# A change to a kernel

A Trainium2 kernel in raw Bass. Each change is traced through the code before it is run; then its result is given, and at the end why.

## The inputs

The reference program's inputs, by name, type and shape:

~~~text
L0_attn_hidden: float32 [16, 256, 128]
L0_attn_W_ctrl: float32 [128, 864]
L0_attn_b_ctrl: float32 [864]
L0_attn_W_block: float32 [64, 2, 2]
L0_attn_qconv_w: float32 [128, 4]
L0_attn_kconv_w: float32 [128, 4]
L0_attn_vconv_w: float32 [128, 4]
L0_attn_rms_m_w: float32 [8]
L0_attn_rms_v_w: float32 [128]
L0_attn_W_out: float32 [256, 128]
L0_attn_b_out: float32 [128]
L0_ffn_w_gate: float32 [352, 128]
L0_ffn_w_up: float32 [352, 128]
L0_ffn_w_down: float32 [128, 352]
~~~

## The kernel

This version passes the check below. Parts that the changes do not touch are left out, as marked.

~~~python
import concourse.bass as bass
from concourse import mybir
from contextlib import ExitStack
NB, NT, D = 16, 256, 128
NH, HD = 16, 8
F = 352
TAPS = 4
BACK = TAPS - 1
# ... lines 9 to 15 stand in the diff
NG = NTOK // 128
QB = 16
HH = 8
LO = D // HH
# ... lines 20 to 26 left out
KPAIRS = 8
PREP = 14
# ... lines 29 to 31 left out
DONE0 = {"xnt": 1, "k": 2, "ab": 3, "v": 4, "ang": 5, "gates": 6, "cand": 7, "q": 8, "rot": 10}
EVAC = {"xnt": 1, "q": 2, "k": 3, "ang": 4, "v": 5, "cand": 6, "gates": 7, "ab": 8}
EVAC0 = {"xnt": 1, "k": 2, "ab": 3, "v": 4, "ang": 5, "cand": 6, "gates": 7, "q": 9}
# ... lines 35 to 40 stand in the diff
    ALU, ACT, AX = mybir.AluOpType, mybir.ActivationFunctionType, mybir.AxisListType
    MUL, ADD, SUB = ALU.mult, ALU.add, ALU.subtract
    with ExitStack() as ctx:
        def sb(name, shape):
            return ctx.enter_context(nc.sbuf_tensor(name, shape, fp32))
        def bank(name):
# ... lines 47 to 51 left out
        ident = sb("ident", [128, 128])
# ... lines 53 to 56 left out
        W_UG, W_ANG, W_CAND, W_Q, W_AB, W_OG = 0, 128, 256, 384, 768, 800
# ... lines 58 to 72 left out
        HID = [sb(f"HID{p}", [128, NG * F]) for p in range(2)]
        HM = sb("HM", [128, NG * F])
        wq_src = HID[1][:, 0:NWQ]
        setup = sb("PQ", [128, NM * LO * (2 * HD + 1)])
        PQ = [setup[:, 0:NM * LO * (HD + 1)].rearrange("q (m l i) -> q m l i", m=NM, l=LO),
# ... lines 78 to 85 left out
        X = sb("X", [128, NG, 128])
        XR = sb("XR", [128, NG, 128])
        XN = [sb(f"XN{p}", [128, NG, 128]) for p in range(2)]
# ... lines 89 to 92 left out
        XH, XM = sb("XH", [128, 512]), sb("XM", [128, 512])
# ... lines 94 to 97 left out
        HQT = [sb(f"HQT{i}", [128, 3, 128]) for i in range(2)]
# ... lines 99 to 104 left out
        XNT = [sb(f"XNT{p}", [128, NB, CT]) for p in range(2)]
        XC = sb("XC", [128, NB, BACK + CT])
# ... lines 107 to 110 left out
        OC = sb("OC", [128, 2, NTOK])
# ... lines 112 to 117 left out
        KK = [sb(f"KK{p}", [128, NM, 4, LO]) for p in range(2)]
# ... lines 119 to 124 left out
        S = sb("S", [128, 2 * NM + 1, 2, HD, HD])
# ... lines 126 to 128 left out
        R = sb("R", [128, 2, NM, LO])
        RS = sb("RS", [128, 2 * NM * LO])
# ... lines 131 to 133 left out
        PJ = [bank("PJ0"), bank("PJ1")]
        GATE_B, UP_B, T_B, O_B, K_B, D_B = (bank(n) for n in ("GATE_B", "UP_B", "T_B", "O_B", "K_B", "D_B"))
        VV = T_B[:, 400:400 + NG]
        HALF_SUMS = (GATE_B[:, 0:256], UP_B[:, 0:256])
        SPREAD = (T_B, GATE_B, UP_B)
        SS = GATE_B[:, F:F + 4 * CT]
        RM = T_B[:, 0:4 * NM]
        KB = K_B[:, :].rearrange("q (m v l) -> q m v l", v=4, l=LO)
        OP = D_B[:, 0:256].rearrange("q (x n) -> q x n", x=2)
        PD = D_B[:, 256:256 + 2 * LO].rearrange("q (l x) -> q l x", x=2)
# ... lines 144 to 151 left out
        vo_st, ov_in = sem("vec_stored"), sem("vec_outs_loaded")
        zqk_st, zv_st, z_st = sem("qk_stored"), sem("v_stored"), sem("rest_stored")
        names = ("q_odd q0_sq q0_ss q0_st k0_ri prep0 prepq ln_mean ln_var n_high ln_stats ln_aggr ln_std ln_rstd xn_ready pj_done pj_evac f_evac n_ready f_ready sc_ready "
                 "rc_done sq_ready ss_ready st_ready ri_ready prepb cq_ready reads_early rotated prod pred delta outer decay state gs "
                 "vprod vec vec_out kb vr_set reads rd_red rsq rms_sum rms_sd rms_inv vsq fin_m fin_v vsd vinv v2 sm outsum out_ready "
                 "qxd xoff qxp hoff xq_tr xqt gu sg hmul qhd qhp ht_tr ht dn gl gg og gt lastsum last_ready r_copy late_odd xc last_sq last_sum early_red fin_half").split()
        s = {n: sem(n) for n in names}
        block = ctx.enter_context(nc.Block())
        def num(ch):
            return 2 * ch[0] + ch[1]
        def move(ch, d):
# ... lines 163 to 175 left out
        def has(c, d):
            return c is None or 0 <= c + d < NC
# ... lines 178 to 191 left out
        def reads_bank(bank, m0=0, m1=NM):
            return bank[:, :].rearrange("q (x m l) -> q x m l", x=2, l=LO)[:, :, m0:m1, :]
# ... lines 194 to 219 left out
        def done(c, what):
# ... lines 221 to 330 left out
        def _(sp):
# ... lines 332 to 501 left out
            def after():
                last = (NC // 2 - 1, 1)
# ... lines 504 to 511 left out
        def _(pool):
# ... lines 513 to 558 left out
            def reads_odd(ch):
# ... lines 560 to 562 left out
                if past(2 * c):
                    pool.wait_ge(s["rd_red"], 2 * c)
                reads_times(ch, 1, 0, NM, NM * p + 1)
            def reads_even(ch):
# ... lines 567 to 569 left out
                own_delta(ch, 0, NM, s["reads"], 1)
            def early_reads(ch, m0, m1):
                c, p = num(ch), ch[1]
                pool.wait_ge(s["state"], NM * c + m1)
                pool.wait_ge(s["q_odd"], c + 1)
                pool.wait_ge(s["rd_red"], 2 * c)
                reads_times(ch, 1, m0, m1, NM * p + 1 + m0, s["reads_early"])
                reads_times(ch, 0, m0, m1, NM * p + m0, s["reads_early"])
                own_delta(ch, m0, m1, s["reads_early"], 1)
            def late_even(ch):
                c, p = num(ch), ch[1]
                pool.wait_ge(s["state"], NM * c + NM - 1)
                reads_times(ch, 0, EARLY, NM, NM * p + EARLY)
                pool.wait_ge(s["delta"], NM * c + NM)
                own_delta(ch, EARLY, NM, s["reads"], 3)
# ... lines 585 to 592 stand in the diff
                    g.tensor_tensor(RO[p][:, :, x:CT:2].rearrange("q (h j) m -> q m h j", j=HD),
                                    R[:, x].rearrange("q m (h j) -> q m h j", j=HD),
                                    bcast(rq[:, x * 32:x * 32 + 32].rearrange("q (m h) -> q m h", h=2), 3, HD),
                                    MUL).then_inc(s["reads"], 1)
# ... lines 597 to 609 left out
            def rotations(ch):
                c = num(ch)
                pool.wait_ge(s["pj_evac"], evacuated(c, "gates"))
                pool.wait_ge(s["f_evac"], 2 * c + 2)
                g.tensor_tensor(ZR[:, :, 0:2, :], ZR[:, :, 0:2, :], bcast(UPD[:, :].rearrange("q (b t) -> q b t", t=CT), 2, 2), MUL)\
                    .then_inc(s["rotated"], 1)
            def gates(ch):
                (k, p), c = ch, num(ch)
                pool.wait_ge(s["gl"], c + 1)
# ... lines 619 to 621 left out
                g.tensor_tensor(GG[p][:, :], GL[:, :], GT[p][:, :], MUL).then_inc(s["gg"], 1)
# ... lines 623 to 743 left out
            def after():
                last = (NC // 2 - 1, 1)
# ... lines 746 to 749 left out
        def _(act):
# ... lines 751 to 790 left out
            def ln_normal(ch):
# ... lines 792 to 797 left out
                for t in range(NG):
                    a.activation(XN[p][:, t, :], X[:, t, :], ACT.Identity, bias=ln_sd[p][:, t, 2:3],
                                 scale=ln_sd[p][:, t, 1:2]).then_inc(s["xn_ready"], 1)
# ... lines 801 to 812 left out
            def copy_xnt(ch):
                (k, p), c = ch, num(ch)
                act.wait_ge(s["pj_done"], XN1_DONE if c == 1 else done(c, "xnt"))
                src = (T_B if c == 1 else PJ[0])[:, :].rearrange("q (b t) -> q b t", t=CT)
# ... lines 817 to 823 left out
            def evac_qkv(ch, n, first=False):
# ... lines 825 to 833 left out
                src = (O_B if c == 0 and n == 0 else PJ[1 if c == 0 else (1, 0, 0)[n]])[:, :].rearrange("q (b t) -> q b t", t=CT)
# ... lines 835 to 862 left out
            def evac_gates(ch):
# ... lines 864 to 870 left out
                src = PJ[1 if c == 0 else 0][:, :]
# ... lines 872 to 879 left out
            def out_gate(ch):
                (k, p), c = ch, num(ch)
                act.wait_ge(s["og"], c + 1)
                if past(c - 1):
                    act.wait_ge(s["gg"], c - 1)
                a.activation(GT[p][:, :], O_B[:, :], ACT.Sigmoid).then_inc(s["gt"], 1)
            def squares(ch):
# ... lines 887 to 915 left out
            def norms_sqrt(ch):
# ... lines 917 to 919 left out
                if c > 1:
                    act.wait_ge(s["prepb"], PREP * (c - 1) + 1)
# ... lines 922 to 924 left out
            def queries_odd(ch):
                c, p = num(ch), ch[1]
                act.wait_ge(*relaid(lb_qk, c))
                if past(c - 1):
                    act.wait_ge(s["reads"], 6 * (c - 2) + 4)
                a.activation(Q[p][:, 1].rearrange("q m (h i) -> q h i m", i=HD), heads(odd(LB[p], 0)), ACT.Copy).then_inc(s["q_odd"], 1)
            def evac_rotations(ch):
                c = num(ch)
                if past(c):
                    act.wait_ge(z_st, 16 * c)
# ... lines 935 to 940 stand in the diff
                if past(NG * c):
                    act.wait_ge(s["gu"], NG * c)
                a.activation(XQT[:, :], T_B[:, :], ACT.Copy).then_inc(s["xqt"], 1)
            def silu_gate(ch, t):
                c = num(ch)
                act.wait_ge(s["gu"], NG * c + t + 1)
                if past(NG * c + t - 1):
                    act.wait_ge(s["hmul"], NG * c + t - 1)
                a.activation(SG[t % 2][:, :], GATE_B[:, 0:F], ACT.Silu).then_inc(s["sg"], 1)
            def copy_ht(ch, t):
                c = num(ch)
                act.wait_ge(s["ht_tr"], NG * c + t + 1)
                if past(NG * c + t - 1):
                    act.wait_ge(s["dn"], NG * c + t - 1)
                a.activation(HQT[t % 2][:, 0:2, :], T_B[:, 0:256].rearrange("q (n d) -> q n d", d=128), ACT.Copy)
                a.activation(HQT[t % 2][0:F - 256, 2, :], T_B[0:F - 256, 256:384], ACT.Copy).then_inc(s["ht"], 1)
            def silu_down(ch):
                c = num(ch)
                act.wait_ge(s["dn"], NG * c + NG)
                if past(c):
                    act.wait_ge(s["gg"], c)
                a.activation(GL[:, :], O_B[:, :], ACT.Silu).then_inc(s["gl"], 1)
            def reads_square(ch):
                c = num(ch)
                act.wait_ge(s["rd_red"], 2 * c + 2)
# ... lines 966 to 985 stand in the diff
                if past(6 * c):
                    act.wait_ge(s["reads"], 6 * c)
                a.activation(rq[:, :], RM, ACT.Sqrt).then_inc(s["rms_sd"], 1)
            def last_sqrt():
                act.wait_ge(s["last_sum"], 2)
                a.activation(rq[:, :], rq[:, :], ACT.Sqrt).then_inc(s["rms_sd"], 1)
            def vec_square(ch):
                (k, p), c = ch, num(ch)
                act.wait_ge(ov_in, 16 * c + 16)
                if c < NC - 1:
                    act.wait_ge(s["sm"], c + 1)
                else:
                    act.wait_ge(s["rc_done"], NC)
                a.activation(vec_tile(c)[:, :], OC[:, 1, :], ACT.Square, scale=D ** -0.5).then_inc(s["vsq"], 1)
# ... lines 1000 to 1003 left out
            def vec_scale(ch):
                c = num(ch)
                act.wait_ge(s["vinv"], c + 1)
                for t in range(NG):
                    ins = a.activation(vec_tile(c)[:, t * 128:(t + 1) * 128], vec_bank(c)[:, t * 128:(t + 1) * 128], ACT.Copy,
                                       scale=v_s[:, 1, t:t + 1])
                ins.then_inc(s["v2"], 1)
# ... lines 1011 to 1043 left out
            def body(ch, c):
# ... lines 1045 to 1158 left out
                elif c < NC - 1:
# ... lines 1160 to 1166 left out
                    silu_gate(ch, 1)
                    x_offset(nxt)
                    if has(c, 2):
                        evac_qkv(nxt2, 0)
                    silu_gate(ch, 2)
                    if has(c, 2):
                        evac_qkv(nxt2, 1)
                        evac_ang(nxt2)
                        angle_round(nxt2)
                    silu_gate(ch, 3)
# ... lines 1177 to 1192 stand in the diff
                    reads_sqrt(prv)
                    if has(c, 2):
                        squares(nxt2)
                    queries_odd(nxt)
                    h_offset(ch)
                    if has(c, 2):
                        norms_sqrt(nxt2)
                    if has(c, -2):
                        vec_scale(prv2)
                    if has(c, 3):
                        ln_normal(nxt3)
                    copy_xqt(nxt)
                    if has(c, 2):
# ... lines 1206 to 1214 stand in the diff
                    silu_gate(ch, 3)
                    for t in range(NG):
                        copy_ht(prv, t)
# ... lines 1218 to 1224 stand in the diff
                        copy_ht(ch, t)
# ... lines 1226 to 1234 stand in the diff
                vec_square(last)
                vec_sqrt(last)
                vec_scale(last)
                store_out(act, last, range(2))
# ... lines 1239 to 1241 left out
        def _(dve):
            v = nc.vector
            def ln_stats(ch):
                (k, p), c = ch, num(ch)
                dve.wait_ge(x_in, 64 * c + 64)
                for t in range(NG):
                    v.bn_stats(ln_st[p][:, t, :], X[:, t, :]).then_inc(s["ln_stats"], 1)
# ... lines 1249 to 1286 left out
            def h_mul(ch, t):
                c = num(ch)
                dve.wait_ge(s["sg"], NG * c + t + 1)
                if past(NG * (c - 1)):
                    dve.wait_ge(s["ht_tr"], NG * (c - 1))
                v.tensor_tensor(HID[ch[1]][:, t * F:(t + 1) * F], SG[t % 2][:, :], up_bank(c, t)[:, 0:F], MUL).then_inc(s["hmul"], 1)
# ... lines 1293 to 1299 left out
            def query_dots():
                dve.wait_ge(s["prepq"], 1)
                v.tensor_reduce(CQ[:, 1].rearrange("q h m -> q m h"), PR[:, 1].rearrange("q m (h i) -> q m h i", i=HD), AX.X, ADD)\
                    .then_inc(s["cq_ready"], 1)
            def pair_dots(ch):
                c = num(ch)
                dve.wait_ge(s["prepb"], PREP * c + 3)
                if past(PREP * (c - 1) + 6):
                    dve.wait_ge(s["prepb"], PREP * (c - 1) + 6)
                v.tensor_reduce(CQ[:, :, :, :].rearrange("q x h m -> q x m h"),
                                PR[:, :, :, :].rearrange("q x m (h i) -> q x m h i", i=HD), AX.X, ADD)\
                    .then_inc(s["cq_ready"], 1)
            def angle_round(ch):
                c = num(ch)
                dve.wait_ge(s["pj_evac"], evacuated(c, "ang"))
# ... lines 1315 to 1327 stand in the diff
                dve.wait_ge(s["q_odd"], c + 1)
                dve.wait_ge(s["rd_red"], 2 * c)
                v.tensor_tensor(PQ[1][:, EARLY:NM, :, 0:HD].rearrange("q m (h j) i -> q (m h) j i", j=HD),
                                S[:, NM * p + 1 + EARLY:NM * p + 1 + NM].rearrange("q m h j i -> q (m h) j i"),
                                bcast(Q[p][:, 1, EARLY:NM, :].rearrange("q m (h i) -> q (m h) i", i=HD), 2, HD), MUL)\
                    .then_inc(s["late_odd"], 1)
            def late_reduce(ch, x):
                c = num(ch)
                if x:
                    dve.wait_ge(s["late_odd"], 1)
                else:
                    dve.wait_ge(s["reads"], 6 * c + 4)
                v.tensor_reduce(R[:, x, EARLY:NM, :].rearrange("q m l -> q (m l)"),
                                PQ[x][:, EARLY:NM, :, :].rearrange("q m l i -> q (m l) i"), AX.X, ADD).then_inc(s["rd_red"], 1)
            def reads_inv(ch):
                c = num(ch)
                dve.wait_ge(s["rms_sd"], c + 1)
                v.reciprocal(rq[:, :], rq[:, :]).then_inc(s["rms_inv"], 1)
            def reads_norm_last(ch):
# ... lines 1347 to 1349 left out
                for x in range(2):
                    v.tensor_tensor(RO[p][:, :, x:CT:2].rearrange("q (h j) m -> q m h j", j=HD),
                                    R[:, x].rearrange("q m (h j) -> q m h j", j=HD),
                                    bcast(rq[:, x * 32:x * 32 + 32].rearrange("q (m h) -> q m h", h=2), 3, HD),
                                    MUL).then_inc(s["reads"], 1)
# ... lines 1355 to 1366 stand in the diff
                dve.wait_ge(s["st_ready"], c + 1)
                v.tensor_tensor(sums, sums, q_sq[c % 3][:, :, :].rearrange("q h (m x) -> q x m h", x=2), ADD)\
                    .then_inc(s["last_sum"], 1)
            def ln_normal(ch):
                (k, p), c = ch, num(ch)
                dve.wait_ge(s["ln_rstd"], 2 * c + 2)
                for t in range(NG):
                    v.tensor_scalar(XN[p][:, t, :], X[:, t, :], ln_sd[p][:, t, 1:2], ln_sd[p][:, t, 2:3], MUL, ADD)\
# ... lines 1375 to 1379 left out
            def final_sum(ch):
# ... lines 1381 to 1384 left out
                v.tensor_tensor(sum_tile(c)[:, :], sums_bank(c)[:, :], vec_tile(c)[:, :], ADD).then_inc(s["sm"], 1)
            def gate_vec_last(ch):
# ... lines 1387 to 1389 left out
                dve.wait_ge(s["gg"], c + 1)
                v.tensor_tensor(t, t, GG[ch[1]][:, :], MUL).then_inc(s["lastsum"], 1)
                dve.wait_ge(xr_in, 64 * c + 64)
                dve.wait_ge(s["lastsum"], 1)
                v.tensor_tensor(t, t, residual_tile(c).rearrange("q g d -> q (g d)"), ADD).then_inc(s["lastsum"], 1)
# ... lines 1395 to 1400 left out
                v.tensor_tensor(t, HALF_SUMS[n], GG[ch[1]][:, half], MUL).then_inc(s["lastsum"], 1)
                dve.wait_ge(s["lastsum"], 3 + n)
                v.tensor_tensor(t, t, vec_tile(c)[:, half], ADD).then_inc(s["last_ready"], 1)
# ... lines 1404 to 1424 left out
            def load_keys(ch, m):
                p, n = ch[1], NM * num(ch) + m
                if past(n):
                    dve.wait_ge(s["outer"], n)
                v.tensor_copy(KB, KK[p][:, m:m + KPAIRS, :, :]).then_inc(s["kb"], 1)
# ... lines 1430 to 1437 left out
            def pair_step(ch, m, fill):
# ... lines 1439 to 1446 left out
                def vec(place):
                    if place in places:
                        t, part = places[place]
# ... lines 1450 to 1463 left out
                v.tensor_reduce(PD.rearrange("q l x -> q x l"), MP[:, :, :, :, :].rearrange("q x h j i -> q x (h j) i"),
                                AX.X, ADD).then_inc(s["pred"], 1)
# ... lines 1466 to 1471 left out
                v.tensor_tensor(OP.rearrange("q x (h j i) -> q x h j i", j=HD, i=HD),
                                bcast(keys[:, 2:4, :].rearrange("q x (h i) -> q x h i", i=HD), 3, HD),
                                bcast(DT[p][:, m, :, :].rearrange("q (h j) x -> q x h j", j=HD), 4, HD), MUL)\
                    .then_inc(s["outer"], 1)
                vec(4)
                dve.wait_ge(s["outer"], n + 1)
                if m == NM - 1:
                    if past(7 * (c - 1) + 3):
                        dve.wait_ge(s["reads"], 6 * (c - 1) + 3)
                for hl in range(2):
                    ins = v.scalar_tensor_tensor(S[:, new, hl].rearrange("q j i -> q (j i)"),
                                                 S[:, slot, hl].rearrange("q j i -> q (j i)"), GA[p][:, hl, m:m + 1],
                                                 OP[:, 0, hl * 64:(hl + 1) * 64], MUL, ADD)
                ins.then_inc(s["decay"], 1)
                if places.get(5, (0, 0))[1]:
# ... lines 1487 to 1493 stand in the diff
                                OP[:, 1], ADD).then_inc(s["state"], 1)
                if places.get(5, (0, 0))[1] and (places[5][0] + 1) % VSLOTS == 0:
# ... lines 1496 to 1503 left out
            def before():
# ... lines 1505 to 1539 left out
                for n in range(2):
                    ins = v.tensor_scalar(w_os[:, n, :], w_o[:, n, :], rms_cols[:, n:n + 1], None, MUL)
# ... lines 1542 to 1603 left out
            def third_fill(ch, m):
# ... lines 1605 to 1629 left out
                elif m == 14:
                    reads_inv(prv)
                elif m == 15:
                    final_sum(prv2)
            def middle_fill(ch, m):
# ... lines 1635 to 1639 left out
                if m == 0:
                    inv_norms(nxt)
                elif m == 1:
# ... lines 1643 to 1653 stand in the diff
                    pair_dots(nxt)
                elif m == 7:
                    h_mul(ch, 3)
                elif m == 8:
                    h_scale(ch)
                elif m == 10:
                    vec_inv(prv2)
                    if has(c, 3):
                        ln_inverse(nxt3)
                elif m == 12:
                    reads_inv(prv)
# ... lines 1665 to 1668 left out
            def last_fill(ch, m):
                prv, prv2 = move(ch, -1), move(ch, -2)
                if m in (0, 1, 2):
# ... lines 1672 to 1681 stand in the diff
            def body(ch, c):
                k, p = ch
                if c == 0:
                    dve.wait_ge(s["prep0"], 13)
                else:
                    dve.wait_ge(s["prepb"], PREP * c + PREP - 1)
                if past(16 * (c - 1)):
# ... lines 1689 to 1699 stand in the diff
                mean_squares_last(last)
                reads_inv(last)
                reads_norm_last(last)
                final_sum(last2)
                vec_inv(last)
                gate_vec_last(last)
                finish_last(last, 0)
                finish_last(last, 1)
            run_chunks(dve, before, body, after)
        @block.tensor
        def _(pe):
            mm, tr = nc.tensor.matmul, nc.tensor.transpose
            def turn(c, u):
# ... lines 1713 to 1715 left out
                elif c == 1 and u < 3:
                    if u:
                        pe.wait_ge(s["f_evac"], u)
                elif u < 2:
                    if past(2 * c - 1 + u):
                        pe.wait_ge(s["f_evac"], 2 * c - 1 + u)
# ... lines 1722 to 1725 left out
            TAP_OF = {1: 0, 2: 1, 4: 2}
            TURNS0 = ((1, -1), (2, W_AB), (3, -1), (4, W_ANG), (5, W_UG), (6, W_CAND))
            TAP_OF0 = {1: 1, 3: 2, 9: 0}
            def transpose_xn(ch):
# ... lines 1730 to 1732 left out
                for t in range(NG):
                    ins = tr((T_B if c == 1 else PJ[0])[:, t * 128:(t + 1) * 128], XN[p][:, t, :], ident[:, :])
                ins.then_inc(s["pj_done"], 1)
            def project(ch, u, col):
# ... lines 1737 to 1740 left out
                if col < 0:
                    o = (O_B if u == 9 else PJ[u % 2])[:, :].rearrange("q (b t) -> q b t", t=CT)
                    for j in range(TAPS):
                        ins = mm(o, w_tap[:, (TAP_OF if c else TAP_OF0)[u], j, :], XC[:, :, j:j + CT], start=(j == 0), stop=(j == TAPS - 1))
                else:
                    w = 32 if col == W_AB else 128
                    ins = mm(PJ[u % 2][0:w, :].rearrange("q (b t) -> q b t", t=CT), w_all[:, col:col + w],
# ... lines 1748 to 1756 left out
            def transpose_xq(ch):
# ... lines 1758 to 1766 left out
                for t in range(NG):
                    ins = tr(T_B[:, t * 128:(t + 1) * 128], XH[:, t * 128:(t + 1) * 128], ident[:, :])
                ins.then_inc(s["xq_tr"], 1)
            def sumsq(ch, gates=None):
# ... lines 1771 to 1775 left out
                pe.wait_ge(s["sg"], NG * (c - 1) if gates is None else gates)
                for i in range(HD):
                    ins = mm(SS.rearrange("q (h t) -> q h t", h=2), ident[:, :],
                             SQ[:, :, :].rearrange("q (h i) t -> q h i t", i=HD)[:, :, i, :],
                             start=(i == 0), stop=(i == HD - 1))
                ins.then_inc(s["ss_ready"], 1)
            def sumsq_half(n, ready, semaphore, gates=0):
                pe.wait_ge(ready, 1)
                if gates:
                    pe.wait_ge(s["sg"], gates)
                for i in range(HD):
                    ins = mm(SS.rearrange("q (h t) -> q h t", h=2)[:, :, n * CT:(n + 1) * CT], ident[:, :],
                             SQ[:, :, n * CT:(n + 1) * CT].rearrange("q (h i) t -> q h i t", i=HD)[:, :, i, :],
                             start=(i == 0), stop=(i == HD - 1))
                ins.then_inc(semaphore, 1)
            def reads_meansq(ch):
                c = num(ch)
                pe.wait_ge(s["rsq"], c + 1)
                pe.wait_ge(s["ht"], NG * c + NG)
# ... lines 1795 to 1797 left out
                for j in range(HD):
                    mm(RM, ident[:, :], RS[:, :].rearrange("q (n j) -> q n j", j=HD)[:, :, j],
                             start=(j == 0), stop=False)
# ... lines 1801 to 1826 stand in the diff
                if roots:
                    pe.wait_ge(s["st_ready"], roots)
                elif t == 0 and c > 1:
                    pe.wait_ge(s["st_ready"], min(c + 2, NC))
                if past(NG * c + t):
                    pe.wait_ge(s["sg"], NG * c + t)
                mm(GATE_B[:, 0:F], XQT[:, t * 128:(t + 1) * 128], w_gu[:, 0, :], start=True, stop=True)
                if t == (c == NC - 1) and c > 2:
                    pe.wait_ge(s["sm"], c - 1)
                if c == NC - 1:
                    pe.wait_ge(s["hmul"], NG * c + max(t - 1, 0))
                    if t == 0:
                        pe.wait_ge(s["f_evac"], 2 * NC)
                elif past(NG * c + t):
                    pe.wait_ge(s["hmul"], NG * c + t)
                mm(up_bank(c, t)[:, 0:F], XQT[:, t * 128:(t + 1) * 128], w_gu[:, 1, :], start=True, stop=True)\
                    .then_inc(s["gu"], 1)
            def down(ch, t):
                c = num(ch)
                if t == 0:
                    pe.wait_ge(s["qhp"], 4 * c + 4)
                    pe.wait_ge(s["xqt"], min(c + 2, NC))
# ... lines 1849 to 1852 left out
                if t < NG:
                    if past(NG * c + t):
                        pe.wait_ge(s["ht"], NG * c + t)
                    for n in range(3):
                        w = min(128, F - 128 * n)
                        ins = tr(T_B[0:w, n * 128:(n + 1) * 128], HID[ch[1]][:, t * F + 128 * n:t * F + 128 * n + w], ident[:, :])
                    ins.then_inc(s["ht_tr"], 1)
                if t > 0:
                    u = t - 1
                    if t == 1:
                        if c == NC - 1:
                            pe.wait_ge(s["v2"], c - 1)
                        else:
                            pe.wait_ge(s["gt"], c + 2)
                    pe.wait_ge(s["ht"], NG * c + u + 1)
                    for n in range(3):
                        w = min(128, F - 128 * n)
                        ins = mm(O_B[:, u * 128:(u + 1) * 128], HQT[u % 2][0:w, n, :], w_dn[0:w, n, :],
                                 start=(n == 0), stop=(n == 2))
                    ins.then_inc(s["dn"], 1)
            def out_gate(ch):
                c, p = num(ch), ch[1]
                if past(c):
                    pe.wait_ge(s["gt"], c)
                else:
                    pe.wait_ge(s["pj_evac"], EVAC0["q"])
                if past(c - 1):
                    pe.wait_ge(s["gl"], c - 1)
                if c > 2:
                    pe.wait_ge(s["v2"], c - 2)
                mm(O_B[:, :], ones_row[:, :], bog_row[:, :], start=True, stop=False)
                for t in range(NG):
                    ins = mm(O_B[:, t * 128:(t + 1) * 128], XNT[p][:, 4 * t:4 * t + 4, :].rearrange("q b t -> q (b t)"), w_all[:, W_OG:W_OG + 128],
                             start=False, stop=(t == NG - 1))
                ins.then_inc(s["og"], 1)
            def final_reads(ch):
                c = num(ch)
                if c == NC - 1:
# ... lines 1891 to 1897 stand in the diff
                    for n in range(2):
                        for t in range(2):
                            ins = mm(HALF_SUMS[n][:, t * 128:(t + 1) * 128], OC[:, 0, (2 * n + t) * 128:(2 * n + t + 1) * 128],
                                     w_os[:, 0, :], start=False, stop=(t == 1))
                        ins.then_inc(s["fin_half"], 1)
                    return
                if c == NC - 2:
                    pe.wait_ge(s["hmul"], NG * NC)
                else:
                    pe.wait_ge(s["hmul"], NG * (c + 3))
                mm(sums_bank(c)[:, :], ones_row[:, :], bout_row[:, :], start=True, stop=False)
                pe.wait_ge(oc_in, 16 * c + 16)
                for t in range(NG):
                    ins = mm(sums_bank(c)[:, t * 128:(t + 1) * 128], OC[:, 0, t * 128:(t + 1) * 128], w_os[:, 0, :],
                             start=False, stop=(t == NG - 1))
                ins.then_inc(s["fin_m"], 1)
            def final_vec(ch):
                c = num(ch)
                if c < NC - 1:
                    pe.wait_ge(s["vsq"], c + 1)
# ... lines 1918 to 1924 stand in the diff
                    pe.wait_ge(s["v2"], c - 1)
                for t in range(NG):
                    mm(vec_bank(c)[:, t * 128:(t + 1) * 128], OC[:, 1, t * 128:(t + 1) * 128], w_os[:, 1, :], start=True, stop=True)
                if c == NC - 1:
                    pe.wait_ge(s["vsq"], c + 1)
                pe.wait_ge(s["xqt"], min(c + 3, NC))
                pe.wait_ge(s["ht"], NG * min(c + 2, NC))
# ... lines 1932 to 1934 left out
                for t in range(NG):
                    ins = mm(VV[:, t:t + 1], vec_tile(c)[:, t * 128:(t + 1) * 128], ones_col[:, :], start=True, stop=True)
                ins.then_inc(s["fin_v"], 1)
            def before():
                pe.wait_ge(ones_set, 2)
                pe.wait_ge(row_in, 16)
                def spread_taps(n):
                    mm(SPREAD[n][:, :], ones_row[:, :], conv_row[:, n * 512:(n + 1) * 512], start=True, stop=True).then_inc(conv_b, 1)
# ... lines 1943 to 1963 left out
                for n in range(2):
                    for t in range(3):
                        w = min(128, F - 128 * t)
                        ins = tr((GATE_B, UP_B)[n][:, 128 * t:128 * t + w],
                                 wq_src[0:w, (3 * n + t) * 128:(3 * n + t + 1) * 128], ident[0:w, 0:w])
                    ins.then_inc(wt_tr, 1)
                for t in range(3):
                    w = min(128, F - 128 * t)
                    ins = tr(T_B[0:w, 128 * t:128 * t + 128], wq_src[:, 768 + 128 * t:768 + 128 * t + w], ident[:, :])
                ins.then_inc(wt_tr, 1)
            def body(ch, c):
# ... lines 1975 to 2025 left out
                elif c == 2:
# ... lines 2027 to 2043 left out
                    out_gate(nxt)
                elif c < NC - 1:
                    if c > 1:
                        gate_up(ch, 0)
                    if has(c, 2):
                        transpose_xn(nxt2)
                    for t in range(NG + 1):
                        down(prv, t)
# ... lines 2052 to 2065 stand in the diff
                        project(nxt2, *TURNS[4])
                        project(nxt2, *TURNS[5])
                        project(nxt2, *TURNS[6])
                    if has(c, -2):
                        final_vec(prv2)
                    reads_meansq(prv)
                    if has(c, 2):
                        sumsq(nxt2)
                    if has(c, -2):
                        final_reads(prv2)
                    transpose_xq(nxt)
                    if has(c, 2):
                        rotate(nxt2)
                    out_gate(nxt)
                else:
                    for t in range(NG):
                        gate_up(ch, t)
# ... lines 2083 to 2100 stand in the diff
                final_reads(last)
            run_chunks(pe, before, body, after)
def kernel(**inputs):
# ... lines 2104 to 2110 left out
    ug, ang, cand, q, k, v, al, be, og = (slice(off[i], off[i + 1]) for i in range(9))
    ab = np.array([(off[6] + 2 * hh + hl, off[7] + 2 * hh + hl)[n] for hh in range(HH) for n in range(2) for hl in range(2)])
    cols = [W[:, ug], W[:, ang], W[:, ang], W[:, cand], W[:, q], W[:, k], W[:, v], W[:, ab], W[:, og]]
# ... lines 2114 to 2145 left out
~~~

## The check

Each version is built for the chip and then run in the instruction-level simulator with its race detector on. The run must end, and the outputs must be finite and agree with the reference within bounds. A version can fail by a data race, a semaphore race, a deadlock, NaN or inf, wrong values, a read of memory that it has not written, or a refusal by the build. The simulator fills memory that was never written with NaN and refuses most reads of bytes that still belong to an earlier tile. The race detector takes semaphore waits and drains, with what follows from them, as order. Queue order serves between TensorE's matmuls and transposes, except in the row-tile case below; on another engine it does not order a compute instruction's write after an earlier compute instruction's read, whatever the distance. It also counts as data races, when nothing orders them, two engines on one PSUM bank and 32-partition quadrant, reads included; two matmuls from different row tiles of one tiling mode into one bank and quadrant; and two Pool instructions in which different Q7 cores both read or both write the same 16 partitions, the cores being counted from each operand's start partition. A wait on an engine's compute instruction covers its earlier compute instructions. Most reads of SBUF or PSUM bytes last written under another tensor's name are refused, padding included.

## Change 1, to the kernel above

~~~diff
--- before.py
+++ after.py
@@ -9,7 +9,6 @@
 CT = 32
 EARLY = 13
 MID = 8
-PE_READS = 5
 NC = NT // CT
 NM = CT // 2
 NTOK = NB * CT
@@ -35,6 +34,7 @@
 XN1_DONE, XN1_EVAC = 9, 8
 LAGS = {0: 6, 1: 3}
 KEYS_SP = 12
+KEYS_ACT = 3
 def build(nc, hidden, wcols, bcols, conv_rows, conv_cols, wblk, wffn_gate, wffn_up, wffn_down,
           wout, rmsm_col, rmsv_col, b_og, b_out, out, qkscr, vscr, zscr, abscr, rscr):
     fp32, i32 = mybir.dt.float32, mybir.dt.int32
@@ -585,8 +585,6 @@
             def reads_norm(ch):
                 (k, p), c = ch, num(ch)
                 pool.wait_ge(s["rms_inv"], c + 1)
-                if c >= PE_READS:
-                    pool.wait_ge(s["r_copy"], c - PE_READS + 1)
                 if past(16 * c):
                     pool.wait_ge(ro_st, 16 * c)
                 for x in range(2):
@@ -935,6 +933,12 @@
                 for f in range(2):
                     act.wait_ge(s["pj_done"], done(c, "rot") + f)
                     a.activation(ZR[:, :, f, :], PJ[1 - f if c == 0 else f][:, :].rearrange("q (b t) -> q b t", t=CT), ACT.Copy).then_inc(s["f_evac"], 1)
+            def load_keys(ch, m):
+                c, p = num(ch), ch[1]
+                if m == 0:
+                    act.wait_ge(s["prepb"], PREP * c + PREP - 1)
+                act.wait_ge(s["outer"], NM * c + m)
+                a.activation(KB, KK[p][:, m:m + KPAIRS, :, :], ACT.Copy).then_inc(s["kb"], 1)
             def copy_xqt(ch):
                 c = num(ch)
                 act.wait_ge(s["xq_tr"], c + 1)
@@ -966,20 +970,14 @@
                 if past(c):
                     act.wait_ge(s["rms_sum"], c)
                 a.activation(RS[:, :], R[:, :, :, :].rearrange("q x m l -> q (x m l)"), ACT.Square, scale=HD ** -0.5).then_inc(s["rsq"], 1)
-            def reads_copy(ch, part=None):
-                c = num(ch)
-                m0, m1 = ((0, MID), (MID, EARLY))[part] if c == NC - 1 else (0, NM)
-                src = reads_bank(PJ[0] if c < NC - 1 else (GATE_B, UP_B)[part], m0, m1)
-                if c == NC - 1:
-                    act.wait_ge(s["early_red"], 2 * part + 2)
-                else:
-                    act.wait_ge(s["rd_red"], 2 * c + 2)
+            def reads_copy(ch):
+                c = num(ch)
+                src = reads_bank(GATE_B, 0, MID).rearrange("q x m l -> q x (m l)")
+                act.wait_ge(s["early_red"], 2)
                 act.wait_ge(s["rms_sum"], c)
-                a.activation(RS[:, :].rearrange("q (x m l) -> q x m l", x=2, l=LO)[:, :, m0:m1, :].rearrange("q x m l -> q x (m l)"),
-                             src.rearrange("q x m l -> q x (m l)"), ACT.Square, scale=HD ** -0.5).then_inc(s["rsq"], 1)
+                a.activation(reads_bank(RS, 0, MID).rearrange("q x m l -> q x (m l)"), src, ACT.Square, scale=HD ** -0.5)
                 act.wait_ge(s["reads"], 6 * c)
-                a.activation(R[:, :, m0:m1, :].rearrange("q x m l -> q x (m l)"), src.rearrange("q x m l -> q x (m l)"), ACT.Copy)\
-                    .then_inc(s["r_copy"], 1)
+                a.activation(R[:, :, 0:MID, :].rearrange("q x m l -> q x (m l)"), src, ACT.Copy).then_inc(s["r_copy"], 1)
             def reads_sqrt(ch):
                 c = num(ch)
                 act.wait_ge(s["rms_sum"], c + 1)
@@ -1177,16 +1175,16 @@
                     if has(c, 2):
                         evac_qkv(nxt2, 2)
                         evac_cand(nxt2)
+                        load_keys(ch, KPAIRS)
                     if has(c, -2):
                         vec_square(prv2)
-                    if c > PE_READS:
-                        reads_copy(prv)
-                    else:
-                        reads_square(prv)
+                    reads_square(prv)
                     if has(c, 2):
                         sine(nxt2)
                     if has(c, -2):
                         vec_sqrt(prv2)
+                    if not has(c, 2):
+                        load_keys(ch, KPAIRS)
                     if has(c, 3):
                         ln_moments(nxt3)
                         ln_root(nxt3)
@@ -1206,9 +1204,14 @@
                         evac_gates(nxt2)
                         evac_ab(nxt2)
                         evac_rotations(nxt2)
-                    out_gate(nxt)
+                    if has(c, 2):
+                        load_keys(nxt, 0)
+                        out_gate(nxt)
+                    else:
+                        out_gate(nxt)
+                        silu_gate(nxt, 0)
+                        load_keys(nxt, 0)
                 else:
-                    silu_gate(ch, 0)
                     vec_square(prv2)
                     silu_gate(ch, 1)
                     silu_gate(ch, 2)
@@ -1218,7 +1221,8 @@
                     silu_down(prv)
                     h_offset(ch)
                     vec_sqrt(prv2)
-                    reads_copy(prv)
+                    load_keys(ch, KPAIRS)
+                    reads_square(prv)
                     vec_scale(prv2)
                     reads_sqrt(prv)
                     for t in range(NG):
@@ -1226,9 +1230,8 @@
                     vec_square(prv)
                     silu_down(ch)
                     vec_sqrt(prv)
-                    reads_copy(ch, 0)
+                    reads_copy(ch)
                     vec_scale(prv)
-                    reads_copy(ch, 1)
             def after():
                 last = (NC // 2 - 1, 1)
                 last_sqrt()
@@ -1315,13 +1318,17 @@
                 if past(c):
                     dve.wait_ge(s["f_ready"], c)
                 v.tensor_scalar(YN[:, :], YA[:, :], ROUND_INT, ROUND_INT, ADD, SUB).then_inc(s["n_ready"], 1)
-            def reads_reduce(ch, x):
-                c = num(ch)
-                dve.wait_ge(s["reads"], 6 * c + (1 if x else 4))
+            def reads_reduce(ch, x, m0=0, m1=NM):
+                c = num(ch)
+                if m1 < NM:
+                    dve.wait_ge(s["reads_early"], 6 - 2 * x)
+                else:
+                    dve.wait_ge(s["reads"], 6 * c + (1 if x else 4))
                 if past(6 * c):
                     dve.wait_ge(s["reads"], 6 * c)
-                v.tensor_reduce(R[:, x, :, :].rearrange("q m l -> q (m l)"),
-                                PQ[x][:, :, :, :].rearrange("q m l i -> q (m l) i"), AX.X, ADD).then_inc(s["rd_red"], 1)
+                ins = v.tensor_reduce(R[:, x, m0:m1, :].rearrange("q m l -> q (m l)"),
+                                      PQ[x][:, m0:m1, :, :].rearrange("q m l i -> q (m l) i"), AX.X, ADD)
+                ins.then_inc(s["rd_red" if m1 == NM else "early_red"], 1)
             def late_odd(ch):
                 c, p = num(ch), ch[1]
                 dve.wait_ge(s["state"], NM * c + NM)
@@ -1355,12 +1362,13 @@
             def mean_squares_last(ch):
                 c = num(ch)
                 dve.wait_ge(s["rd_red"], 2 * c + 2)
-                reads = R[:, :, EARLY:NM, :].rearrange("q x m l -> q x (m l)")
-                squares = RS[:, :].rearrange("q (x m l) -> q x m l", x=2, l=LO)[:, :, EARLY:NM, :]
+                dve.wait_ge(s["early_red"], 4)
+                reads = R[:, :, MID:NM, :].rearrange("q x m l -> q x (m l)")
+                squares = RS[:, :].rearrange("q (x m l) -> q x m l", x=2, l=LO)[:, :, MID:NM, :]
                 v.scalar_tensor_tensor(squares.rearrange("q x m l -> q x (m l)"), reads, 1.0 / HD, reads, MUL, MUL)\
                     .then_inc(s["last_sq"], 1)
                 dve.wait_ge(s["last_sq"], 1)
-                dve.wait_ge(s["r_copy"], NC - PE_READS + 1)
+                dve.wait_ge(s["r_copy"], 1)
                 v.tensor_reduce(rq[:, :], RS[:, :].rearrange("q (n j) -> q n j", j=HD), AX.X, ADD).then_inc(s["last_sum"], 1)
                 sums = rq[:, :].rearrange("q (x m h) -> q x m h", x=2, h=2)
                 dve.wait_ge(s["last_sum"], 1)
@@ -1487,7 +1495,7 @@
                     vec_step(ch, *places[5])
                 else:
                     vec(5)
-                if m == KPAIRS - 1:
+                if m == KPAIRS - 1 and c < KEYS_ACT:
                     load_keys(ch, KPAIRS)
                 dve.wait_ge(s["decay"], n + 1)
                 v.tensor_tensor(S[:, new].rearrange("q h j i -> q (h j i)"), S[:, new].rearrange("q h j i -> q (h j i)"),
@@ -1643,11 +1651,10 @@
                     h_mul(ch, 0)
                 elif m == 2:
                     x_scale(nxt)
-                    if c <= PE_READS:
-                        reads_reduce(prv, 1)
+                    reads_reduce(prv, 1)
                 elif m == 3:
                     h_mul(ch, 1)
-                elif m == 4 and c <= PE_READS:
+                elif m == 4:
                     reads_reduce(prv, 0)
                 elif m == 5:
                     h_mul(ch, 2)
@@ -1672,10 +1679,13 @@
                     h_mul(ch, m + 1)
                 elif m == 3:
                     h_scale(ch)
-                elif m == 8:
+                elif m in (4, 5):
+                    reads_reduce(prv, 5 - m)
+                elif m == 7:
                     vec_inv(prv2)
+                elif m == 9:
+                    reads_inv(prv)
                 elif m == 10:
-                    reads_inv(prv)
                     final_sum(prv2)
                 elif m == 14:
                     vec_inv(prv)
@@ -1689,11 +1699,14 @@
                     dve.wait_ge(vo_st, 16 * (c - 1))
                 if c == 0:
                     dve.wait_ge(s["vr_set"], 2)
-                load_keys(ch, 0)
+                if c <= KEYS_ACT:
+                    load_keys(ch, 0)
                 for m in range(NM):
                     pair_step(ch, m, first_fill if c == 0 else last_fill if c == NC - 1 else middle_fill)
             def after():
                 last, last2 = (NC // 2 - 1, 1), (NC // 2 - 1, 0)
+                reads_reduce(last, 1, MID, EARLY)
+                reads_reduce(last, 0, MID, EARLY)
                 late_odd(last)
                 late_reduce(last, 0)
                 late_reduce(last, 1)
@@ -1801,26 +1814,13 @@
                 pe.wait_ge(*((s["st_ready"], c + 1) if c else (s["q0_st"], 1)))
                 mm(RM.rearrange("q (x m h) -> q x m h", x=2, h=2), ident[:, :], q_sq[c % 3][:, :, :].rearrange("q h (m x) -> q x m h", x=2),
                    start=False, stop=True).then_inc(s["rms_sum"], 1)
-            def reads_sum(ch, x, m0=0, m1=NM):
-                c = num(ch)
-                if c == NC - 1:
-                    done, bank = s["early_red"], (UP_B if m0 else GATE_B)
-                    pe.wait_ge(s["reads_early"], (6 if m0 else 3) - 2 * x)
-                    if m0:
-                        pe.wait_ge(s["sm"], NC - 1)
-                    else:
-                        pe.wait_ge(s["sg"], NG * NC)
-                else:
-                    done, bank = s["rd_red"], PJ[0]
-                    pe.wait_ge(s["reads"], 6 * c + (1 if x else 4))
-                    if c > PE_READS:
-                        pe.wait_ge(s["r_copy"], c - PE_READS)
-                    else:
-                        pe.wait_ge(s["f_evac"], 2 * NC)
+            def reads_sum(ch, x):
+                pe.wait_ge(s["reads_early"], 3 - 2 * x)
+                pe.wait_ge(s["sg"], NG * NC)
                 terms = HD + 1 - x
                 for i in range(terms):
-                    ins = mm(reads_bank(bank, m0, m1)[:, x], ident[:, :], PQ[x][:, m0:m1, :, i], start=(i == 0), stop=(i == terms - 1))
-                ins.then_inc(done, 1)
+                    ins = mm(reads_bank(GATE_B, 0, MID)[:, x], ident[:, :], PQ[x][:, 0:MID, :, i], start=(i == 0), stop=(i == terms - 1))
+                ins.then_inc(s["early_red"], 1)
             def gate_up(ch, t, roots=None):
                 c = num(ch)
                 pe.wait_ge(s["xqt"], c + 1)
@@ -1891,7 +1891,7 @@
                     pe.wait_ge(s["sg"], NG * NC)
                     pe.wait_ge(s["hmul"], NG * NC)
                     pe.wait_ge(s["sm"], NC - 1)
-                    pe.wait_ge(s["r_copy"], NC - PE_READS + 1)
+                    pe.wait_ge(s["r_copy"], 1)
                     for n in range(2):
                         mm(HALF_SUMS[n], ones_row[:, :], bout_row[:, 0:256], start=True, stop=False)
                     pe.wait_ge(oc_in, 16 * c + 16)
@@ -1918,7 +1918,7 @@
                 else:
                     pe.wait_ge(ov_in, 16 * c + 16)
                 if c == NC - 2:
-                    pe.wait_ge(s["r_copy"], c - PE_READS + 1)
+                    pe.wait_ge(s["f_evac"], 2 * NC)
                 else:
                     pe.wait_ge(s["gl"], min(c + 2, NC))
                 if c == NC - 1:
@@ -2052,14 +2052,10 @@
                     gate_up(ch, 1)
                     if has(c, 2):
                         project(nxt2, *TURNS[0])
-                    if c > PE_READS:
-                        reads_sum(prv, 1)
                     gate_up(ch, 2)
                     if has(c, 2):
                         project(nxt2, *TURNS[1])
                         project(nxt2, *TURNS[2])
-                    if c > PE_READS:
-                        reads_sum(prv, 0)
                     gate_up(ch, 3)
                     if has(c, 2):
                         project(nxt2, *TURNS[3])
@@ -2083,18 +2079,14 @@
                     for t in range(NG + 1):
                         down(prv, t)
                     final_vec(prv2)
-                    reads_sum(prv, 1)
-                    reads_sum(prv, 0)
                     reads_meansq(prv)
                     final_reads(prv2)
                     for t in range(NG + 1):
                         down(ch, t)
                     final_vec(prv)
-                    reads_sum(ch, 1, 0, MID)
-                    reads_sum(ch, 0, 0, MID)
+                    reads_sum(ch, 1)
+                    reads_sum(ch, 0)
                     final_reads(prv)
-                    reads_sum(ch, 1, MID, EARLY)
-                    reads_sum(ch, 0, MID, EARLY)
             def after():
                 last = (NC // 2 - 1, 1)
                 final_vec(last)
~~~

### Trace

1. Hunks in order.
- Constants: `PE_READS` goes, `KEYS_ACT = 3` comes.
- Pool `reads_norm`: the `r_copy` wait goes.
- ACT gains `load_keys` (K_B, `outer`, `prepb`, `kb`).
- ACT `reads_copy` now covers only the last chunk's pairs 0..8 from GATE_B (`early_red`, `r_copy`, RS, R). Its body gains key loads, returns to `reads_square`, and moves `silu_gate(nxt, 0)` forward at chunk 6.
- DVE `reads_reduce` gains a range and can increment `early_red`.
- `mean_squares_last` covers MID..NM and waits for `early_red` 4 and `r_copy` 1.
- DVE key loads are limited to early chunks, and the fills move.
- `after` gains two ranged reductions.
- PE `reads_sum` keeps only pairs 0..8 into GATE_B.
- `final_reads` and `final_vec` change waits, and PE bodies lose calls.

2. Numbers: NC = 8, NM = 16, LO = 128/8 = 16, KPAIRS = 8, MID = 8, EARLY = 13. One key load is 8·4·16 = 512 fp32, which is 2 KiB and exactly one bank. An fp32 ScalarE write to PSUM is legal by the Trainium skill's PSUM page. R and RS have 512 elements each, so `reads_bank(RS, 0, MID)` fits.

3. Is every key load issued exactly once? DVE loads both halves for c = 0, 1, 2 and the first half for c = 3, giving `kb` 7. The printed ACT branch `elif c < NC - 1` issues the second half of c and the first half of c+1. If it serves c = 3..6, it makes loads 8..15, and the last branch makes load 16. The earlier ACT branches are left out; PE's own branch for `c == 2` fits this split. The count agrees.

4. Can ACT overwrite keys still being read? The load at (c, m) waits `outer >= NM*c + m`. For c = 3, m = 8 that is 56, the outer product of pair 7, which is the last printed reader of `keys` in that half. A DVE increment covers DVE's earlier instructions. `prepb >= PREP*c + PREP - 1` matches the wait DVE makes for KK. In m = 8 loads no new `prepb` wait is needed, as ACT already made it, or DVE made it before reaching `outer` 56.

5. Do two engines incrementing `kb` race? ACT's first increment follows `outer` 56, which DVE reaches after its seventh load. DVE never increments `kb` again. That pair is ordered.

6. Does an ACT key load deadlock? At c = 4, `load_keys(ch, 8)` needs `outer` 72. Before it DVE needs `h_mul(ch, 3)` at the latest by fill 7, and `silu_gate(ch, 3)` stands earlier on ACT. `reads_reduce(prv)` needs Pool reads only. `reads_inv(prv)` is at fill 12, after pair 7. `load_keys(nxt, 0)` needs `outer` 80: `reads_sqrt(prv)` and `vec_scale(prv2)` stand before it on ACT. `out_gate(nxt)` follows, but chunk c's printed DVE fills do not need it. No cycle is visible.

7. Chunk 6: `silu_gate(nxt, 0)` waits `gu` 29. PE `gate_up` for (7, 0) needs `sg` 28, `hmul` 28, `xqt` 8, `st_ready` 8 and `f_evac` 16, all reached without the later key load. Its `sm` wait falls at t = 1. This closes.

8. Chunk 7: `load_keys(ch, KPAIRS)` waits `outer` 120. DVE fill 7 `vec_inv(prv2)` uses `vec_sqrt(prv2)`, already ahead on ACT. Fills 4 and 5 reduce reads of chunk 6, giving `rd_red` 14 for `reads_square(prv)`. `reads_inv(prv)` at fill 9 then follows. No cycle here either.

9. `final_vec` for c = 6 now waits `f_evac` 16. Its former wait protected PJ reads that no longer exist on PE; the last rotation evacuation is what remains. The definition of `vec_bank` is left out.

10. Now `early_red`. Before, PE alone incremented it, to 1..4 in queue order, and ACT waited 2 and 4. Now PE `reads_sum(ch, 1)` and `reads_sum(ch, 0)` do `ins.then_inc(s["early_red"], 1)`, two increments. DVE `after` does two more through `s["rd_red" if m1 == NM else "early_red"]` with m1 = EARLY = 13. ACT `reads_copy` waits `act.wait_ge(s["early_red"], 2)`.

11. Are the DVE increments ordered after PE's? DVE waits `reads_early >= 6 - 2*x`, that is 4 and then 6, and `reads >= 42`. Both are Pool counts. PE waits `reads_early` 1 and 3, plus `sg` 32. Pool's second `early_reads(ch, 8, 13)` writes pairs 8..12 of PQ, and its printed waits are `state`, `q_odd`, `rd_red`. None mentions `early_red`, `r_copy` or anything PE does after `reads_sum`. `reads` 42 is the output of `reads_norm` for chunk 6, which comes from `reads_meansq(prv)`, long before.

12. Might the DVE stream itself supply the order? Its last fill with a cross-engine wait is m = 14, `vec_inv(prv)`. That follows ACT `vec_sqrt(prv)`, which follows PE `final_vec(prv)`. On PE, `reads_sum(ch, 1)` is issued only after `final_vec(prv)`; on ACT, `reads_copy(ch)` stands after `vec_sqrt(prv)`. So the chain reaches just short of both the PE increments and the ACT wait. Fill 15 has no entry in the last chunk. `after` starts directly with the two reductions.

13. Consequence by hand: suppose PE is delayed at `reads_sum`. DVE finishes both reductions, `early_red` reads 2, ACT passes and reads GATE_B pairs 0..8 before the sums exist. With the other schedule PE supplies the 2 and the DVE increments come later, yet nothing orders them with ACT's wait. Either way different increments can meet the wait. The `mean_squares_last` wait of 4 needs all four and is sound.

14. Remaining places. Does RS conflict? ACT writes pairs 0..8 after `rms_sum` 7, DVE writes 8..16 after `reads_inv` of chunk 6, so both follow PE's read of RS, and the reduce waits `r_copy` 1. R pairs are disjoint, and `reads` 42 guards both writers. `final_reads(last)` writes GATE_B after `r_copy` 1. UP_B no longer carries reads, and its `sm` wait remains in `final_reads`. These close.

15. Forecast: the key loads look sound. The shared `early_red` is the fault: ACT's wait for 2 can be satisfied by two PE or two DVE increments that no printed line orders. The semaphore ambiguity stands ahead of the possible GATE_B data race that results from it. The doubt is an ordering wait in the left-out Pool lines.

Verdict before the run: it fails with a semaphore race (chance of passing: 10 in 100).

### Result

The version failed with a semaphore race.

~~~text
SemaphoreRace: DVE (I-5485) increments semaphore 216:early_red from 2 to 3 and is not ordered after Activation (I-2144)'s wait for it >= 2, which can be met by PE (I-6774) (incremented it to 1), PE (I-6785) (incremented it to 2) and also by PE (I-6774) (incremented it to 1) and this update: on hardware the wait may pass after either.
~~~

## Trying a fix

Steps 10 to 13 found it. PE's two `reads_sum` increments are I-6774 and I-6785; DVE I-5485 adds one from `reads_reduce`, unordered against ACT's wait I-2144 for 2. Counting both DVE reductions on `rd_red`, which only DVE increments in the printed code, leaves `early_red` to PE.

~~~diff
--- before.py
+++ after.py
@@ -1329,5 +1329,5 @@
                 ins = v.tensor_reduce(R[:, x, m0:m1, :].rearrange("q m l -> q (m l)"),
                                       PQ[x][:, m0:m1, :, :].rearrange("q m l i -> q (m l) i"), AX.X, ADD)
-                ins.then_inc(s["rd_red" if m1 == NM else "early_red"], 1)
+                ins.then_inc(s["rd_red"], 1)
             def late_odd(ch):
                 c, p = num(ch), ch[1]
@@ -1362,6 +1362,5 @@
             def mean_squares_last(ch):
                 c = num(ch)
-                dve.wait_ge(s["rd_red"], 2 * c + 2)
-                dve.wait_ge(s["early_red"], 4)
+                dve.wait_ge(s["rd_red"], 2 * c + 4)
                 reads = R[:, :, MID:NM, :].rearrange("q x m l -> q x (m l)")
                 squares = RS[:, :].rearrange("q (x m l) -> q x m l", x=2, l=LO)[:, :, MID:NM, :]
~~~

Only PE's two sums can now meet the `early_red` wait. The ranged reductions raise `rd_red` from 14 to 16 and the late ones to 18, so `mean_squares_last` waits for 2 * 7 + 4. Its `r_copy` wait still covers pairs 0..8. Printed waits of other engines ask for at most 14. The risks are a left-out wait for 16 and a fault hidden behind the first, likely in the moved key loads; both look small. Chance of passing: 85 in 100.

The patched version passed the check.

The pass confirms that `early_red`, incremented by PE alone, serves ACT's wait for 2, and that 18 on `rd_red` covers DVE's four reductions of the last chunk; the patched version was not run on a chip. The patch cures the fault and adds no wait, so DVE may still reduce pairs 8..12 beside PE's sums. It gives up nothing of the change. No left-out wait on `rd_red` failed the check.

## Why change 1 failed

The rule behind the message: an increment that a wait does not count, and that could stand in for one that it counts, has to be ordered after that wait, or after the increments that the wait counted. In the starting kernel PE alone incremented `early_red`, to 4, so its queue put the third and fourth increments after the two that ACT counted.

A chip would be exposed too: the engines run independently, so ACT could square and copy an unfinished x = 0 sum while PE writes the same bank, which the Trainium skill's PSUM page gives as a collision with wrong read data. That outcome was not run.

The trace in hindsight. Steps 10 to 13 decided it, and they hold. Step 13 names two PE or two DVE increments; the message names the mix of one PE and one DVE, which the same missing order allows. The possible GATE_B race that step 15 ranks second goes with the fault: in the patched version only PE increments `early_red`. The pass also settles, for this check, the key loads of steps 3 to 8, with the order on ACT that step 8 judged, and the changed `final_vec` wait of step 9. Steps 3 and 9 leaned on left-out lines (the earlier ACT branches, `vec_bank`), and step 12 on a `pair_step` that is printed only in part.

To carry over. When part of a job moves to another engine but keeps its old semaphore, list every wait on that semaphore and check that the new engine's increments are ordered after each lower-threshold wait, or after the increments that it counts; otherwise, where such an increment could stand in for a counted one, the count no longer says whose work is done.
